# A change to a kernel

A Trainium2 kernel in raw Bass. Each change is traced through the code before it is run; then its result is given, and at the end why.

## The inputs

The reference program's inputs, by name, type and shape:

~~~text
r_items: int32 [2048]
r_users: int32 [2048]
r_history_users: int32 [2048, 100]
L0_rec_item_table: float32 [12500, 128]
L0_rec_user_table: float32 [62500, 128]
L0_rec_W1: float32 [384, 1024]
L0_rec_b1: float32 [1024]
L0_rec_g1: float32 [1024]
L0_rec_be1: float32 [1024]
L0_rec_a1: float32 [1]
L0_rec_W2: float32 [1024, 512]
L0_rec_b2: float32 [512]
L0_rec_g2: float32 [512]
L0_rec_be2: float32 [512]
L0_rec_a2: float32 [1]
L0_rec_W3: float32 [512, 1]
L0_rec_b3: float32 [1]
~~~

## The kernel

This version passes the check below. Parts that the changes do not touch are left out, as marked.

~~~python
import itertools
from contextlib import ExitStack
import concourse.bass as bass
from concourse import mybir
P = 128
F32 = mybir.dt.float32
I32 = mybir.dt.int32
ALU = mybir.AluOpType
ACT = mybir.ActivationFunctionType
AX_X = mybir.AxisListType.X
GROUP = 4
GROUPS = 4
RING = GROUP * GROUPS
MIN_SLOTS = 20
FIRST_SLOTS = RING + 4 * GROUP
TOP = 8
END_PARTS = ((0, 2), (2, 1), (3, 1))
OWN_SLOTS = 5
DICE_EPS = 0.001
BN_EPS = 1e-05
CHUNK = 256
FILLERS = (10, 8)
SIGNED = 6
def recommender_kernel(nc, items, users, history, item_table, user_table, W1, b1, g1, be1, a1,
                       W2, b2, g2, be2, a2, W3, b3, out):
    B, HIST = history.shape
    N_ITEM, D = item_table.shape
    N_USER = user_table.shape[0]
    D_IN, D1 = W1.shape
    D2 = W2.shape[1]
    TILES = B // P
    KX, M1, M2 = D_IN // P, D1 // P, D2 // P
    spans = [(0, P), (P, P)] + [(b, CHUNK) for b in range(CHUNK, B, CHUNK)]
    N_SPANS = len(spans)
    NARROW = 2
    DIRECT = 4
    QUARTER = 4 * P
    Z_DVE = 2
    FIRST = 2 * P
    Z_POOL = 1
    EARLY = 8
    LOW, HIGH = HIST // 2, HIST - MIN_SLOTS
    BINS = HIGH - LOW + 1
    LAST, LAST_ITEM = N_USER - 1, N_ITEM - 1
    SLOTS = TILES * HIST
    COLS = SLOTS + HIST + 2 * RING
    PAIRS = SLOTS // GROUP + TILES + 1
    assert D == P and D_IN == 3 * P and B % CHUNK == 0 and TILES * P == B
    assert CHUNK == 2 * P and N_USER % 2 == 0 and BINS * TILES <= 512 and 2 * TILES * TILES <= 512
    with ExitStack() as ctx:
        def sb(name, shape, dt=F32):
            return ctx.enter_context(nc.sbuf_tensor(name, shape, dt))
        def sem(name):
            return ctx.enter_context(nc.semaphore(name))
        h1 = sb("h1", [P, M1, B])
        w1 = sb("w1", [P, KX, D1])
        w2 = sb("w2", [P, M1, D2])
        wide = sb("wide", [P, 4 * B])
        work = sb("work", [P, 3 * M1 * CHUNK])
        WHOSE, OUT = HIST, HIST + 2
        ROW = HIST + 4
# ... lines 62 to 187 left out
        ps = ctx.enter_context(nc.psum_tensor("ps", [P, 8, 512], F32))
# ... lines 189 to 219 left out
        RING_W = 5
# ... lines 221 to 245 left out
        bins_summed = sem("bins_summed")
        places_found = sem("places_found")
        more_found = [sem(f"more_found{i}") for i in range(2)]
        more_used = [sem(f"more_used{i}") for i in range(2)]
        own_places_found = [sem(f"own_places_found{i}") for i in range(2)]
        whose_kept = sem("whose_kept")
        plan_ready = sem("plan_ready")
        par_turned = sem("par_turned")
        par_ready = sem("par_ready")
        own_placed = [sem(f"own_placed{i}") for i in range(2)]
        rows_placed = sem("rows_placed")
        tile_kept = sem("tile_kept")
        slot_no_made = sem("slot_no_made")
        turned = sem("turned")
        both_kept = sem("both_kept")
        top_found = sem("top_found")
        keys_cut = sem("keys_cut")
        sorted_out = sem("sorted_out")
        idx_ready = sem("idx_ready")
        landed = [sem(f"landed{j}") for j in range(RING)]
        arrived = sem("arrived")
        stream_over = sem("stream_over")
        user_set = sem("user_set")
        item_set = sem("item_set")
        user_kept = sem("user_kept")
        last_dotted = sem("last_dotted")
        last_weighed = sem("last_weighed")
        last_ready = sem("last_ready")
        multiplied = sem("multiplied")
        dotted = sem("dotted")
        scored = sem("scored")
        slot_scaled = sem("slot_scaled")
        rows_free = sem("rows_free")
        end_scaled = sem("end_scaled")
        end_multiplied = sem("end_multiplied")
        end_dotted = sem("end_dotted")
        end_scored = sem("end_scored")
        pair_summed = sem("pair_summed")
        pooled = sem("pooled")
        pooled_kept = sem("pooled_kept")
        l1_done = sem("l1_done")
        l1_kept = sem("l1_kept")
        stats_done = sem("stats_done")
        passed = sem("passed")
        aggregated = sem("aggregated")
        bn_rooted = [sem(f"bn_rooted{n}") for n in (1, 2)]
        bn_step = [sem(f"bn_step{n}") for n in (1, 2)]
        bn_ready = [sem(f"bn_ready{n}") for n in (1, 2)]
        normed_act = sem("normed_act")
        normed_other = sem("normed_other")
        normed_first = sem("normed_first")
        col_step = sem("col_step")
        col_summed = sem("col_summed")
        avg_ready = sem("avg_ready")
        dev_ready = sem("dev_ready")
        squared = sem("squared")
        first_squared = sem("first_squared")
        sq_step = sem("sq_step")
        sq_summed = sem("sq_summed")
        var_ready = sem("var_ready")
        rooted = sem("rooted")
        inverted = sem("inverted")
        arg_ready = sem("arg_ready")
        gated = sem("gated")
        dice_done = sem("dice_done")
        l2_done = sem("l2_done")
        l2_kept = sem("l2_kept")
        l2_stats_done = sem("l2_stats_done")
        z_normed = sem("z_normed")
        z_first = sem("z_first")
        z_pool = sem("z_pool")
        z_turned = sem("z_turned")
        z_weighted = sem("z_weighted")
        z_for_count = sem("z_for_count")
        z_counted = sem("z_counted")
        zw_pool = sem("zw_pool")
        means_turned = sem("means_turned")
        guessed = sem("guessed")
        var2_ready = sem("var2_ready")
        rooted2 = sem("rooted2")
        inv2_step = sem("inv2_step")
        arg2_ready = sem("arg2_ready")
        gated2 = sem("gated2")
# ... lines 329 to 335 left out
        N_CONSTS = 16
        IDS_FIXED_1, IDS_FIXED_2 = 6, 14
        BINS_READ = 29
        N_FIRST, N_IDENT = 2, 4
        def hold(eng, semaphore, value):
            if not isinstance(value, int):
                eng.wait_ge(semaphore, value)
                eng.sem_inc(passed, 1)
            elif value > 0:
                eng.wait_ge(semaphore, value)
        def end_of(eng, t):
            return eng.value_load(ends[0:1, t + 1:t + 2], min_val=MIN_SLOTS * (t + 1), max_val=HIST * (t + 1))
        def more_of(eng, i):
            return eng.value_load(more[0:1, i:i + 1], min_val=1, max_val=TILES - OWN_SLOTS)
        def chunk(c):
            return slice(spans[c][0], spans[c][0] + spans[c][1])
        def tiles_of(c):
            return range(spans[c][0] // P, (spans[c][0] + spans[c][1]) // P)
        def dev_of(c):
            return dev[c % 3][:, 0:M1 * spans[c][1]]
        def by_block(flat, m):
            return flat.rearrange("p (m b) -> p m b", m=m)
        def stats_of(c):
            return () if c == 0 else (0, slice(0, CHUNK)) if c == 1 else (c - 1, chunk(c))
        def by_other(c):
            return range(3, M1) if c == 0 else range(0, M1) if c in (2, 4) else range(5, M1) if c == 3 else range(M1 - 2, M1)
        def z_before(q):
            return 0 if q == 0 else 2 * (M2 - Z_DVE) if q == 1 else 2 * (M2 - Z_DVE) + M2 - Z_POOL + (q - 2) * M2
        def others(c):
            return sum(len(by_other(x)) for x in range(1, c + 1))
# ... lines 366 to 390 left out
        def _(pool):
# ... lines 392 to 422 left out
            def set_flags(i):
                pool.wait_ge(prep, (IDS_FIXED_1, IDS_FIXED_2)[i])
                nc.gpsimd.tensor_scalar(people[:, :, OUT + i], ids_fix[:, i * TILES:(i + 1) * TILES], float((LAST, LAST_ITEM)[i]), None,
                                        ALU.is_equal).then_inc(flags_set, 1)
            def gather_own(i, of, idx):
                nc.gpsimd.indirect_dma_start(of, None, (user_table, item_table)[i],
                                             bass.IndirectOffsetOnAxis(idx, 0)).then_inc(own_landed[i], 16)
# ... lines 430 to 441 left out
            def gather(q, j):
                s = q * GROUP + j
                nc.gpsimd.indirect_dma_start(rows[:, s, :], None, user_table,
                                             bass.IndirectOffsetOnAxis(slot_idx[:, s:s + 1], 0)).then_inc(landed[s], 16)
            def relay(q, count):
                for j in range(GROUP):
                    pool.wait_ge(landed[q * GROUP + j], count)
                    pool.sem_inc(arrived, 1)
            for q in range(GROUPS):
                pool.wait_ge(idx_ready, q + 1)
                for j in range(GROUP):
                    gather(q, j)
                    if q and j == GROUP - 2:
                        relay(q - 1, 16)
            pool.wait_ge(plan_ready, 1)
            rings = (end_of(pool, TILES - 1) >> 4) + 1
            assert RING == 16
            with pool.Fori(1, rings) as r:
                for q in range(GROUPS):
                    hold(pool, idx_ready, GROUPS * r + (q + 1))
                    hold(pool, rows_free, GROUPS * r + (q - GROUPS + 1))
                    for j in range(GROUP):
                        gather(q, j)
                        if j == GROUP - 2:
                            if q:
                                relay(q - 1, 16 * r + 16)
                            else:
                                relay(GROUPS - 1, 16 * r)
            relay(GROUPS - 1, 16 * rings)
            pool.sem_inc(stream_over, 1)
            pool.wait_ge(bn_ready[0], 1)
            def normalise(c):
                for k in by_other(c):
                    nc.gpsimd.tensor_scalar(h1[:, k, chunk(c)], h1[:, k, chunk(c)], scale1[:, k:k + 1],
                                            shift1[:, k:k + 1], ALU.mult, ALU.add).then_inc(normed_other, 1)
# ... lines 477 to 491 left out
            def invert_root(of):
# ... lines 493 to 496 left out
                for i in range(3):
# ... lines 498 to 503 left out
                    pool.wait_ge(guessed, 4 * i + 4)
                    nc.gpsimd.tensor_tensor(y, x, y, ALU.mult).then_inc(guessed if i < 2 else inv2_step, 1)
                pool.wait_ge(inv2_step, 2)
                pool.wait_ge(means_turned, 1)
                nc.gpsimd.tensor_tensor(minus_arg[:, of], minus_arg[:, of], y, ALU.mult).then_inc(arg2_ready, 1)
            for q in range(B // QUARTER):
                for k in range(M2):
                    if q == B // QUARTER - 1 and k == M2 // 2:
                        invert_root(slice(EARLY, TILES))
                    of = slice(q * QUARTER, (q + 1) * QUARTER)
                    if q == 0 and k < Z_DVE:
                        pool.wait_ge(z_first, Z_DVE + k + 1)
                    elif q == 0:
                        pool.wait_ge(z_normed, M2 - Z_DVE + (k - Z_DVE) + 1)
                    elif q == 1 and k >= M2 - Z_POOL:
                        pool.wait_ge(z_pool, 1)
                    else:
                        pool.wait_ge(z_normed, z_before(q) + k + 1)
                    nc.gpsimd.tensor_scalar(zw[:, k, of], h2[:, k, of], w3c[:, k:k + 1], ends_f[:, 0:1],
# ... lines 523 to 528 left out
        def _(dve):
# ... lines 530 to 532 left out
            def find_own(i, c, n, at):
# ... lines 534 to 549 left out
                dve.wait_ge(prep, at + 6)
                by_slot = slot_part.rearrange("p (s t) -> p s t", t=TILES)
                nc.vector.tensor_tensor(by_slot, own_slots[i], ids_fix[:, c].unsqueeze(1).to_broadcast(square), ALU.mult).then_inc(prep, 1)
                dve.wait_ge(prep, at + 7)
                nc.vector.tensor_reduce(own_sum[:, c], by_slot, AX_X, ALU.add).then_inc(prep, 1)
                dve.wait_ge(prep, at + 8)
                nc.vector.tensor_copy(own_idx[:, c], own_sum[:, c]).then_inc(own_found, 1)
# ... lines 557 to 604 left out
            def find_places(t, j, of=slice(0, M1)):
                shape = [P, of.stop - of.start, P]
                nc.vector.scalar_tensor_tensor(places[:, of, j, :],
                                               rank.rearrange("p (m j) -> p m j", j=2)[:, of, j].unsqueeze(2).to_broadcast(shape),
                                               -float(t * P), col_no[:, 0:P].unsqueeze(1).to_broadcast(shape),
                                               ALU.add, ALU.is_equal).then_inc(places_found, 1)
            def find_own_places(i, t):
                shape = [P, OWN_SLOTS, P]
                nc.vector.scalar_tensor_tensor(own_places[i], own_rank[:, i, 0:OWN_SLOTS].unsqueeze(2).to_broadcast(shape),
                                               -float(t * P), col_no[:, 0:P].unsqueeze(1).to_broadcast(shape),
                                               ALU.add, ALU.is_equal).then_inc(own_places_found[i], 1)
                with dve.Fori(0, own_more[i]) as s:
                    hold(dve, more_used[i], own_more[i] * t + s + 1)
                    nc.vector.scalar_tensor_tensor(more_places[i][:, :], own_rank[:, i, bass.ds(s + OWN_SLOTS, 1)].to_broadcast([P, P]),
                                                   -float(t * P), col_no[:, 0:P],
                                                   ALU.add, ALU.is_equal).then_inc(more_found[i], 1)
# ... lines 621 to 625 left out
            for i, c, n in both:
                by_slot = slot_part.rearrange("p (s t) -> p s t", t=TILES)
                nc.vector.tensor_tensor(by_slot, own_slots[i], rank_sb[:, :].unsqueeze(1).to_broadcast([P, TILES, TILES]), ALU.mult).then_inc(prep, 1)
                dve.wait_ge(prep, 35 + i)
                nc.vector.tensor_reduce(own_rank[:, i, :], by_slot, AX_X, ALU.add).then_inc(own_ranked, 1)
                dve.wait_ge(own_ranked, i + 1)
            def find_top(t, before):
                hold(dve, keys_cut, before)
                nc.vector.max(top[:, :], ranked[:, t % 2, 0:HIST]).then_inc(top_found, 1)
            def hand_top(col, before):
                hold(dve, top_found, before + 1)
                nc.vector.tensor_scalar(stream[:, bass.ds(col, TOP)], top[:, :], -1.0, float(LAST), ALU.mult, ALU.add).then_inc(sorted_out, 1)
            def cut_top(t, before):
                hold(dve, sorted_out, before + 1)
                of = ranked[:, t % 2, 0:HIST]
                nc.vector.match_replace(of, top[:, :], of, 0.0).then_inc(keys_cut, 1)
# ... lines 642 to 671 left out
            def slots_of(t):
                return dve.value_load(tile_slots[0:1, t:t + 1], min_val=MIN_SLOTS, max_val=HIST)
            def rounds_of(slots):
                return (slots + (TOP - 1)) >> 3
# ... lines 676 to 696 left out
            def layer1_stats(t):
                dve.wait_ge(l1_kept, M1 * (t + 1))
                for m in range(M1):
                    nc.vector.bn_stats(stats1[:, m, t, :], h1[:, m, t * P:(t + 1) * P]).then_inc(stats_done, 1)
# ... lines 701 to 721 left out
            def weigh_end(g, t, bound):
                for i, (j, n) in enumerate(END_PARTS):
                    hold(dve, arrived, g * GROUP + (j + n))
                    part = bass.ds(g * GROUP + (t * GROUP + j), n)
                    nc.vector.tensor_tensor(prod[:, j:j + n, :], rows[:, bass.ds((g & (GROUPS - 1)) * GROUP + j, n), :],
                                            user_now.unsqueeze(1).to_broadcast([P, n, D]), ALU.mult).then_inc(end_multiplied, 1)
                    dve.wait_ge(end_multiplied, i + 1)
                    nc.vector.tensor_reduce(raw[:, part], prod[:, j:j + n, :], AX_X, ALU.add).then_inc(end_dotted, 1)
                    dve.wait_ge(end_dotted, i + 1)
                    nc.vector.scalar_tensor_tensor(score[:, part], slot_no[:, bass.ds(g * GROUP + j, n)], bound, raw[:, part],
                                                   ALU.is_lt, ALU.mult).then_inc(end_scored, 1)
            sorted_before = [first_rounds]
            for t in range(TILES):
                last = t + 1 == TILES
                if t:
                    begin.append(dve.snap(begin[t] + next_slots))
                if t and not last:
                    next_slots = slots_of(t + 1)
                g0, g1 = begin[t] >> 2 if t else 0, begin[t + 1] >> 2
                assert GROUP == 4
                if t:
# ... lines 743 to 760 left out
                nc.vector.tensor_scalar(last_weight[:, :], last_score[:, :], left[:, t:t + 1], None,
                                        ALU.mult).then_inc(last_weighed, 1)
                if t and not last:
                    dve.wait_ge(tile_kept, 2 + t)
                    dve.wait_ge(rows_placed, 2 + t)
                if t and t + 2 < TILES:
                    find_places(t + 2, 0)
                def group(r):
                    if isinstance(r, int) and not t:
                        return r
                    return (dve.snap(r + g0) if t else r).with_bounds(max_val=HIST * (t + 1) // GROUP - 1)
                from_begin = ends_f[:, t:t + 1]
                if last:
# ... lines 774 to 783 left out
                    with dve.Fori(GROUPS, g1 - g0) as r:
                        weigh(group(r), t, ALU.is_ge, from_begin, True)
                elif t == 0:
                    rounds = rounds_of(next_slots)
                    sorted_before.append(sorted_before[t] + rounds)
                    for i in range(2):
                        weigh(group(i), t, ALU.is_ge, from_begin, True)
                        find_own_places(i, t + 1)
                        find_places(1, i)
                    take_parameters()
                    weigh(group(2), t, ALU.is_ge, from_begin, True)
                    weigh(group(3), t, ALU.is_ge, from_begin, True)
                    dve.wait_ge(tile_kept, 2)
                    dve.wait_ge(rows_placed, 2)
                    find_places(2, 0)
                    for i in range(2):
                        weigh(group(4 + i), t, ALU.is_ge, from_begin, True, i)
                    with dve.Fori(2, rounds) as r:
                        col = (r * TOP + begin[1]).with_bounds(max_val=COLS - TOP)
                        find_top(1, sorted_before[0] + r)
                        hand_top(col, sorted_before[0] + r)
                        cut_top(1, sorted_before[0] + r)
                    with dve.Fori(6, g1 - g0) as r:
                        weigh(group(r), t, ALU.is_ge, from_begin, True)
                else:
                    rounds = rounds_of(next_slots)
                    sorted_before.append(sorted_before[t] + rounds)
                    for i in range(2):
                        weigh(group(i), t, ALU.is_ge, from_begin, True, i)
                        find_own_places(i, t + 1)
                    with dve.Fori(2, rounds) as r:
                        weigh(group(r), t, ALU.is_ge, from_begin, True, r)
                    with dve.Fori(rounds, g1 - g0) as r:
                        weigh(group(r), t, ALU.is_ge, from_begin, True)
                if t + 2 < TILES:
                    find_places(t + 2, 1)
                if t and t + 1 < TILES:
                    layer1_stats(t - 1)
                if t < TILES - 1:
                    weigh(g1, t, ALU.is_lt, ends_f[:, t + 1:t + 2])
                else:
                    weigh_end(g1, t, ends_f[:, t + 1:t + 2])
            for m in range(M1):
                if m % 4 == 0:
                    dve.wait_ge(l1_done, 2 * (TILES - 1) + m // 4 + 1)
                nc.vector.bn_stats(stats1[:, m, TILES - 1, :], l1_ps[:, m, :]).then_inc(stats_done, 1)
            for m in range(M1):
                dve.wait_ge(stats_done, M1 * (TILES - 1) + m + 1)
                nc.vector.bn_aggr(mv_end[:, m, :], stats1[:, m, TILES - 2:TILES, :].rearrange("p t s -> p (t s)")).then_inc(bn_step[0], 1)
            n = 2 * M1 + 1
            dve.wait_ge(bn_step[0], n)
            share = 2.0 / TILES
            nc.vector.tensor_tensor(mv_end[:, :, 0], mv_end[:, :, 0], b1c, ALU.add).then_inc(bn_step[0], 1)
            nc.vector.scalar_tensor_tensor(bn_v[:, :], mv[:, :, 1], float(TILES - 2) / 2, mv_end[:, :, 1], ALU.mult, ALU.add).then_inc(bn_step[0], 1)
            dve.wait_ge(bn_step[0], n + 1)
            nc.vector.tensor_tensor(bn_m[:, :], mv[:, :, 0], mv_end[:, :, 0], ALU.subtract).then_inc(bn_step[0], 1)
            dve.wait_ge(bn_step[0], n + 3)
            nc.vector.scalar_tensor_tensor(bn_r[:, :], bn_m[:, :], 1.0 - share, bn_m[:, :], ALU.mult, ALU.mult).then_inc(bn_step[0], 1)
            nc.vector.scalar_tensor_tensor(bn_m[:, :], bn_m[:, :], 1.0 - share, mv_end[:, :, 0], ALU.mult, ALU.add).then_inc(bn_step[0], 1)
            dve.wait_ge(bn_step[0], n + 4)
            nc.vector.tensor_tensor(bn_v[:, :], bn_v[:, :], bn_r[:, :], ALU.add).then_inc(aggregated, 1)
            dve.wait_ge(bn_rooted[0], 1)
            nc.vector.reciprocal(bn_r[:, :], bn_s[:, :]).then_inc(bn_step[0], 1)
            dve.wait_ge(bn_step[0], n + 6)
            nc.vector.tensor_tensor(scale1[:, :], bn_r[:, :], g1c, ALU.mult).then_inc(bn_step[0], 1)
            dve.wait_ge(bn_step[0], n + 7)
            nc.vector.tensor_tensor(bn_m[:, :], bn_m[:, :], scale1[:, :], ALU.mult).then_inc(bn_step[0], 1)
            dve.wait_ge(bn_step[0], n + 8)
            nc.vector.tensor_tensor(shift1[:, :], be1c, bn_m[:, :], ALU.subtract).then_inc(bn_ready[0], 1)
            dve.wait_ge(l1_kept, M1 * TILES)
            dve.wait_ge(bn_ready[0], 1)
            for k in by_other(0):
                nc.vector.tensor_scalar(h1[:, k, chunk(0)], h1[:, k, chunk(0)], scale1[:, k:k + 1],
                                        shift1[:, k:k + 1], ALU.mult, ALU.add).then_inc(normed_first, 1)
            def center(c):
                w = spans[c][1]
                dve.wait_ge(avg_ready, c + 1)
                if c >= 3:
                    dve.wait_ge(dice_done, 2 * (c - 2))
                nc.vector.tensor_tensor(by_block(dev_of(c), M1), h1[:, :, chunk(c)],
                                        avg_ps[c % 2][:, 0:w].unsqueeze(1).to_broadcast([P, M1, w]),
                                        ALU.subtract).then_inc(dev_ready, 1)
            def halve_squares(c, first):
                w = spans[c][1]
                sq = by_block(dev_sq[:, 0:M1 * w], M1)
                if first:
                    dve.wait_ge(squared, c)
                    nc.vector.tensor_tensor(sq[:, 0:4, :], sq[:, 0:4, :], sq[:, 4:8, :], ALU.add).then_inc(sq_step, 1)
                else:
                    dve.wait_ge(sq_step, 2 * c - 1)
                    nc.vector.tensor_tensor(sq[:, 0:2, :], sq[:, 0:2, :], sq[:, 2:4, :], ALU.add).then_inc(sq_step, 1)
                    dve.wait_ge(sq_step, 2 * c)
                    dve.wait_ge(var_ready, c)
                    nc.vector.tensor_tensor(sq_sum[:, 0:w], sq[:, 0, :], sq[:, 1, :], ALU.add).then_inc(sq_summed, 1)
            def halve_blocks(c, first):
                w = spans[c][1]
                half = by_block(col_tree[:, 0:4 * w], 4)
                if first:
# ... lines 882 to 885 left out
                    nc.vector.tensor_tensor(half, h1[:, 0:4, chunk(c)], h1[:, 4:8, chunk(c)], ALU.add).then_inc(col_step, 1)
                else:
                    dve.wait_ge(col_step, 2 * (c - DIRECT) + 1)
                    nc.vector.tensor_tensor(half[:, 0:2, :], half[:, 0:2, :], half[:, 2:4, :], ALU.add).then_inc(col_step, 1)
# ... lines 890 to 893 left out
            def invert(c):
                w = spans[c][1]
                dve.wait_ge(rooted, c + 1)
                nc.vector.reciprocal(inv_ps[c % 2][:, 0:w], root[c % 2][:, 0:w]).then_inc(inverted, 1)
            def scale(c):
                w = spans[c][1]
                dve.wait_ge(inverted, c + 1)
                m = M1 if c else M1 // 2
                for k in range(0, M1, m):
                    of = by_block(dev_of(c), M1)[:, k:k + m, :]
                    nc.vector.tensor_tensor(of, of, inv_ps[c % 2][:, 0:w].unsqueeze(1).to_broadcast([P, m, w]),
                                            ALU.mult).then_inc(arg_ready, 1)
            def mix(c):
                if c == 0:
                    dve.wait_ge(par_ready, 6)
                for half in (slice(0, 4), slice(4, M1)):
                    dve.wait_ge(gated, c + 2 if c else half.stop // 4)
                    nc.vector.scalar_tensor_tensor(h1[:, half, chunk(c)], by_block(dev_of(c), M1)[:, half, :], over[:, 0:1],
                                                   h1[:, half, chunk(c)], ALU.add, ALU.mult).then_inc(dice_done, 1)
            def count_chunk(c):
                at, users_at = stats_of(c)
                dve.wait_ge(l2_kept, M2 * (c + 1))
                for k in range(M2):
                    nc.vector.bn_stats(stats2[:, k, at, :], h2[:, k, users_at]).then_inc(l2_stats_done, 1)
# ... lines 918 to 963 left out
            for users_at, k in itertools.product((slice(0, FIRST), slice(FIRST, QUARTER)), range(Z_DVE)):
                of = h2[:, k, users_at]
                nc.vector.tensor_scalar(of, of, scale2[:, k:k + 1], shift2[:, k:k + 1], ALU.mult, ALU.add).then_inc(z_first, 1)
            def count(t):
                dve.wait_ge(z_for_count, t + 1)
                nc.vector.bn_stats(stats3[:, t, :], counted_ps[t % 3]).then_inc(z_counted, 1)
            def aggregate(t):
                dve.wait_ge(z_counted, t + 1)
                nc.vector.bn_aggr(mv3[:, t, :], stats3[:, t, :]).then_inc(bn_step[1], 1)
            def spread(of):
                dve.wait_ge(bn_step[1], M2 + 3 + of.stop)
                nc.vector.tensor_scalar(var2[:, of], mv3[:, of, 1], float(D2), D2 * DICE_EPS,
                                        ALU.mult, ALU.add).then_inc(var2_ready, 1)
            def make_args(of, before):
                dve.wait_ge(inv2_step, before)
                nc.vector.scalar_tensor_tensor(minus_arg[:, of], mv3[:, of, 0], -1.0, inv2[:, of],
                                               ALU.mult, ALU.mult).then_inc(arg2_ready, 1)
            def sum_up(t):
                dve.wait_ge(gated2, t + 1)
                dve.wait_ge(z_weighted, t + 1)
                nc.vector.scalar_tensor_tensor(gate[:, t, :], gate[:, t, :], over[:, 1:2], weighted_ps[t % RING_W],
                                               ALU.add, ALU.mult, accum_out=y_sum[:, t:t + 1]).then_inc(y_summed, 1)
            first, later = slice(0, EARLY), slice(EARLY, TILES)
            for t in range(EARLY):
                count(t)
                if t:
                    aggregate(t - 1)
            aggregate(EARLY - 1)
            spread(first)
            for t in range(EARLY, TILES):
                if t == TILES - QUARTER // P:
                    dve.wait_ge(rooted2, 1)
                    nc.vector.reciprocal(inv2[:, first], root2[:, first]).then_inc(inv2_step, 1)
                    make_args(first, 1)
                count(t)
                if t > EARLY:
                    aggregate(t - 1)
# ... lines 1001 to 1011 left out
        def _(act):
# ... lines 1013 to 1019 left out
                nc.scalar.activation(hist_sign[i], hist_raw[:, half], ACT.Sign, scale=2.0,
                                     bias=ones[:, 0:1]).then_inc(signs_made, 1)
            act.wait_ge(hist_fixed, 1)
            for t in range(SIGNED):
                of = slice(t * HIST, (t + 1) * HIST)
                nc.scalar.activation(is_last[:, of], hist_fix[:, of], ACT.Sign, scale=-1.0, bias=edge_no[:, 0:1],
                                     accum_out=sign_sum[:, t:t + 1]).then_inc(signs_summed, 1)
            for i, half in enumerate(halves):
                act.wait_ge(hist_fixed, i + 1)
                nc.scalar.activation(hist_low[:, half], hist_fix[:, half], ACT.Relu, scale=-1.0,
                                     bias=half_no[:, 0:1]).then_inc(keys_low, 1)
            for i, half in enumerate(halves):
                act.wait_ge(keys_low, i + 1)
                nc.scalar.activation(people[:, i * M1:(i + 1) * M1, 0:HIST],
                                     hist_low[:, half].rearrange("p (t h) -> p t h", h=HIST), ACT.Relu, scale=-1.0,
                                     bias=last_no[:, 0:1]).then_inc(keys_fixed, 1)
            def keep_rows(t):
                act.wait_ge(rows_placed, t + 1)
                if t >= 2:
                    act.wait_ge(user_kept, t - 1)
                    act.wait_ge(item_set, t - 1)
                nc.scalar.activation(ranked[:, t % 2, :], rows_ps, ACT.Copy).then_inc(tile_kept, 1)
                nc.scalar.activation(whose[:, t, :], rows_ps[:, WHOSE:WHOSE + 2], ACT.Copy).then_inc(whose_kept, 1)
            keep_rows(0)
            act.wait_ge(most_ready, 1)
            for i in range(2):
                with act.Fori(0, more_of(act, i)) as s:
                    hold(act, own_landed[i], s * 16 + (OWN_SLOTS + 1) * 16)
                    nc.scalar.activation(own_rows[i][:, bass.ds(s + OWN_SLOTS, 1), :], next_row[:, i, :], ACT.Copy).then_inc(own_moved[i], 1)
            act.wait_ge(last_loaded, 32)
            act.wait_ge(plan_ready, 1)
            begin = [0]
            def keep_layer1(t, first):
                act.wait_ge(l1_done, 2 * t + first // 4 + 1)
                if t == TILES - 1:
                    act.wait_ge(stats_done, M1 * t + first + 4)
                for m in range(first, first + 4):
                    nc.scalar.activation(h1[:, m, t * P:(t + 1) * P], l1_ps[:, m, :], ACT.Identity,
                                         bias=b1c[:, m:m + 1]).then_inc(l1_kept, 1)
            def scale_rows(g, t, after):
                by_slot = t == TILES - 1 and after is end_scaled
                if not by_slot:
                    hold(act, scored, g + (t + 1))
                for j in range(GROUP):
                    if by_slot:
                        act.wait_ge(end_scored, END_PARTS.index(max(part for part in END_PARTS if part[0] <= j)) + 1)
                    if j == 0:
                        hold(act, pair_summed, g + (t + 1))
                    nc.scalar.activation(scaled[:, j, :], rows[:, bass.ds((g & (GROUPS - 1)) * GROUP + j, 1), :], ACT.Copy,
                                         scale=score[:, bass.ds(g * GROUP + (t * GROUP + j), 1)]).then_inc(
                                             slot_scaled if j < GROUP - 1 else after, 1)
            for t in range(TILES):
                begin.append(end_of(act, t))
                g0, g1 = begin[t] >> 2 if t else 0, begin[t + 1] >> 2
                act.wait_ge(last_weighed, t + 1)
                if t:
                    act.wait_ge(pooled, t)
                nc.scalar.activation(last_scaled[:, :], last_row[:, :], ACT.Copy,
                                     scale=last_weight[:, 0:1]).then_inc(last_ready, 1)
                for i in range(3):
                    scale_rows(g0 + i, t, rows_free)
                    if i == 0:
                        act.wait_ge(turned, t + 1)
                        nc.scalar.activation(both_T[:, :], turn_ps, ACT.Copy).then_inc(both_kept, 1)
                    elif t:
                        keep_layer1(t - 1, 4 * i - 4)
                    elif i == 1:
                        keep_rows(1)
                with act.Fori(g0 + 3, g1) as g:
                    scale_rows(g, t, rows_free)
                if t + 2 < TILES:
                    keep_rows(t + 2)
                scale_rows(g1, t, end_scaled)
                if t == 0:
                    act.wait_ge(par_ready, 2)
                act.wait_ge(pooled, t + 1)
                nc.scalar.activation(pooled_T[:, :], pooled_ps, ACT.Copy).then_inc(pooled_kept, 1)
            act.wait_ge(dried, 1)
            nc.scalar.activation(root_dry[:, :], ones[:, 0:1], ACT.Sqrt)
            keep_layer1(TILES - 1, 0)
            keep_layer1(TILES - 1, 4)
            act.wait_ge(aggregated, 1)
            act.wait_ge(slot_no_made, 4)
            nc.scalar.activation(bn_s[:, :], bn_v[:, :], ACT.Sqrt, bias=bn_eps[:, 0:1], scale=2.0 / TILES).then_inc(bn_rooted[0], 1)
            act.wait_ge(bn_ready[0], 1)
            def normalise(c):
                for k in range(M1):
                    if k not in by_other(c):
                        nc.scalar.activation(h1[:, k, chunk(c)], h1[:, k, chunk(c)], ACT.Identity,
                                             bias=shift1[:, k:k + 1], scale=scale1[:, k:k + 1]).then_inc(normed_act, 1)
            def take_root(c):
                w = spans[c][1]
                act.wait_ge(var_ready, c + 1)
                if c >= 2:
                    act.wait_ge(inverted, c - 1)
                nc.scalar.activation(root[c % 2][:, 0:w], var_ps[:, 0:w], ACT.Sqrt, bias=var_eps[:, 0:1]).then_inc(rooted, 1)
            def square(c):
                if c > 1:
                    act.wait_ge(sq_summed, c - 1)
                elif c:
                    act.wait_ge(var_ready, 1)
                else:
                    act.wait_ge(stream_over, 1)
                act.wait_ge(dev_ready, c + 1)
                n = M1 * spans[c][1]
                if c:
                    nc.scalar.activation(dev_sq[:, 0:n], dev_of(c), ACT.Square).then_inc(squared, 1)
                else:
                    for half in (slice(0, n // 2), slice(n // 2, n)):
                        nc.scalar.activation(dev_sq[:, half], dev_of(c)[:, half], ACT.Square).then_inc(first_squared, 1)
            def open_gate(c):
                n = M1 * spans[c][1] // (1 if c else 2)
                for k in range(1 if c else 2):
                    act.wait_ge(arg_ready, c + 2 if c else k + 1)
                    of = dev_of(c)[:, k * n:(k + 1) * n]
                    nc.scalar.activation(of, of, ACT.Sigmoid).then_inc(gated, 1)
            def keep_layer2(c):
                w = spans[c][1]
                for k in range(M2):
                    act.wait_ge(l2_done, 2 * c + k // 2 + 1)
                    nc.scalar.activation(h2[:, k, chunk(c)], l2_ps[c % 2][:, k, 0:w], ACT.Identity,
                                         bias=b2c[:, k:k + 1], scale=rest[:, 0:1]).then_inc(l2_kept, 1)
# ... lines 1142 to 1166 left out
            def normalise_z(k, of):
                nc.scalar.activation(h2[:, k, of], h2[:, k, of], ACT.Identity, bias=shift2[:, k:k + 1],
                                     scale=scale2[:, k:k + 1]).then_inc(z_normed, 1)
# ... lines 1170 to 1173 left out
            for q in range(1, B // QUARTER):
                for k in range(M2 - Z_POOL if q == 1 else M2):
                    normalise_z(k, slice(q * QUARTER, (q + 1) * QUARTER))
            act.wait_ge(var2_ready, 1)
            nc.scalar.activation(root2[:, 0:EARLY], var2[:, 0:EARLY], ACT.Sqrt).then_inc(rooted2, 1)
            for t in range(TILES):
                if t == 0 or t == EARLY:
                    act.wait_ge(arg2_ready, 1 if t == 0 else 2)
                act.wait_ge(z_turned, t + 1)
                nc.scalar.activation(gate[:, t, :], turned_ps[t % 2], ACT.Sigmoid, bias=minus_arg[:, t:t + 1],
                                     scale=inv2[:, t:t + 1]).then_inc(gated2, 1)
        @block.tensor
        def _(pe):
            pe.wait_ge(consts_made, N_IDENT)
            pe.wait_ge(slots_counted, 2)
            for i in range(2):
                upto = ids_upto[:, (i + 1) * TILES - 1:(i + 1) * TILES]
                mm = nc.tensor.transpose(most_ps[:, i, :], upto, ident[:, :])
            mm.then_inc(most_turned, 1)
            pe.wait_ge(consts_made, N_CONSTS)
            def warm_up(count):
                for _ in range(count):
                    nc.tensor.matmul(filler_ps, ident[:, :], not_before[:, :], start=True, stop=True)
            pe.wait_ge(hist_fixed, 2)
# ... lines 1198 to 1203 left out
            def place_keys(t, j):
                if t:
                    pe.wait_ge(places_found, 2 * t + 3 + j)
                if j == 0 and t:
                    pe.wait_ge(tile_kept, t)
                    pe.wait_ge(whose_kept, t)
                for m in range(M1):
                    if t == 0 and m % 4 == 0:
                        pe.wait_ge(places_found, 2 * j + m // 4 + 1)
                    mm = nc.tensor.matmul(rows_ps, places[:, m, j, :], people[:, 2 * m + j, :],
                                          start=(j == 0 and m == 0), stop=(j == 1 and m == M1 - 1), skip_group_check=True)
                if j == 1:
                    mm.then_inc(rows_placed, 1)
            def place_own(i, t):
                pe.wait_ge(own_places_found[i], t + 1)
                if t == 0:
                    hold(pe, own_moved[i], own_more[i] + 1)
                elif i == 0:
                    pe.wait_ge(user_kept, t)
                    pe.wait_ge(item_set, t)
                of = own_ps[:, i * D:(i + 1) * D]
                def first(s):
                    return nc.tensor.matmul(of, own_places[i][:, s, :], own_rows[i][:, s, :], start=(i == 0 and s == 0),
                                            stop=(i == 1 and s == OWN_SLOTS - 1), skip_group_check=True)
                first(0)
                with pe.Fori(0, own_more[i]) as s:
                    hold(pe, more_found[i], own_more[i] * t + s + 1)
                    nc.tensor.matmul(of, more_places[i][:, :], own_rows[i][:, bass.ds(s + OWN_SLOTS, 1), :], start=False, stop=False,
                                     skip_group_check=True).then_inc(more_used[i], 1)
                for s in range(1, OWN_SLOTS):
                    mm = first(s)
                mm.then_inc(own_placed[i], 1)
            for used in more_used:
                pe.sem_inc(used, 1)
            pe.wait_ge(keys_fixed, 2)
            pe.wait_ge(flags_set, 2)
            place_keys(0, 0)
            place_keys(0, 1)
            own_more = [more_of(pe, i) for i in range(2)]
            place_own(0, 0)
            pe.wait_ge(par_loaded, 16 * 7)
            nc.tensor.transpose(par_ps, par_rows[:, :], ident[0:n_par, 0:n_par]).then_inc(par_turned, 1)
            place_own(1, 0)
            pe.wait_ge(w1_loaded, 16)
            pe.wait_ge(plan_ready, 1)
            begin = [0]
            pe.sem_inc(pair_summed, 1)
            def keep_busy(count):
                for _ in range(count):
                    nc.tensor.matmul(idle_ps, ident[:, :], ident[:, :], start=True, stop=True)
            def layer1_own(t, blocks):
                if blocks.start == 0:
                    pe.wait_ge(both_kept, t + 1)
                if t:
                    pe.wait_ge(l1_kept, M1 * (t - 1) + blocks.stop)
                for m in blocks:
                    for k, of in ((0, P), (2, 0)):
                        nc.tensor.matmul(l1_ps[:, m, :], w1[:, k, m * P:(m + 1) * P], both_T[:, of:of + P],
                                         start=(k == 0 and m == blocks.start), stop=False, skip_group_check=True)
            def layer1_pooled(t):
                pe.wait_ge(pooled_kept, t + 1)
                for m in range(M1):
                    mm = nc.tensor.matmul(l1_ps[:, m, :], w1[:, 1, m * P:(m + 1) * P], pooled_T[:, :],
                                          start=False, stop=True, skip_group_check=True)
                    if m % 4 == 3:
                        mm.then_inc(l1_done, 1)
            def add_rows(g, t, end):
                for j in range(GROUP):
                    if j < GROUP - 1:
                        hold(pe, slot_scaled, g * (GROUP - 1) + (t * (GROUP - 1) + j + 1))
                    elif end:
                        pe.wait_ge(end_scaled, t + 1)
                    else:
                        hold(pe, rows_free, g + 1)
                    mm = nc.tensor.matmul(pooled_ps, scaled[:, j, :], ident[:, :], start=False, stop=False,
                                          skip_group_check=True)
                mm.then_inc(pair_summed, 1)
            for t in range(TILES):
                begin.append(end_of(pe, t))
                g0, g1 = begin[t] >> 2 if t else 0, begin[t + 1] >> 2
                pe.wait_ge(last_ready, t + 1)
                if t:
                    pe.wait_ge(pooled_kept, t)
                nc.tensor.matmul(pooled_ps, last_scaled[:, :], ident[:, :], start=True, stop=False,
                                 skip_group_check=True)
                add_rows(g0, t, False)
                pe.wait_ge(user_kept, t + 1)
                pe.wait_ge(item_set, t + 1)
                if t:
                    pe.wait_ge(both_kept, t)
                nc.tensor.transpose(turn_ps[:, 0:P], own[:, 0, :], ident[:, :])
                nc.tensor.transpose(turn_ps[:, P:2 * P], own[:, 1, :], ident[:, :]).then_inc(turned, 1)
                if t + 1 < TILES:
                    place_own(0, t + 1)
                if t:
                    layer1_pooled(t - 1)
                add_rows(g0 + 1, t, False)
                if t + 1 < TILES:
                    place_own(1, t + 1)
                if t == 0:
                    place_keys(1, 0)
                    place_keys(1, 1)
                elif t + 2 < TILES:
                    place_keys(t + 2, 0)
                add_rows(g0 + 2, t, False)
                layer1_own(t, range(0, 4))
                add_rows(g0 + 3, t, False)
                if t == 0:
                    place_keys(2, 0)
                layer1_own(t, range(4, M1))
                with pe.Fori(g0 + 4, g1) as g:
                    add_rows(g, t, False)
                if t + 2 < TILES:
                    place_keys(t + 2, 1)
                if t == TILES - 1:
                    keep_busy(8)
                add_rows(g1, t, True)
                pe.wait_ge(pair_summed, g1 + (t + 2))
                pe.sem_inc(pooled, 1)
            layer1_pooled(TILES - 1)
            keep_busy(20)
            pe.wait_ge(w2_loaded, 16)
            pe.wait_ge(slot_no_made, 4)
            pe.wait_ge(l1_kept, M1 * TILES)
            def product(c, o):
                w = spans[c][1]
                if o == 0 and c >= 2:
                    pe.wait_ge(l2_kept, M2 * (c - 1))
                for k in range(M1):
                    if o == 0 and k % 4 == 0:
                        pe.wait_ge(dice_done, 2 * c + k // 4 + 1)
                    mm = nc.tensor.matmul(l2_ps[c % 2][:, o, 0:w], w2[:, k, o * P:(o + 1) * P], h1[:, k, chunk(c)],
                                          start=(k == 0), stop=(k == M1 - 1))
                if o % 2:
                    mm.then_inc(l2_done, 1)
            def average(c, blocks):
                w = spans[c][1]
                if c >= 2:
                    pe.wait_ge(dev_ready, c - 1)
                for k in blocks:
                    if k in by_other(c):
                        pe.wait_ge(normed_other if c else normed_first, (others(c - 1) if c else 0) + k - by_other(c).start + 1)
                    else:
                        pe.wait_ge(normed_act, sum(M1 - len(by_other(x)) for x in range(c)) + k + 1)
                    mm = nc.tensor.matmul(avg_ps[c % 2][:, 0:w], mean_of1[:, :], h1[:, k, chunk(c)],
                                          start=(k == 0), stop=(k == M1 - 1))
                if blocks.stop == M1:
                    mm.then_inc(avg_ready, 1)
            def average_sum(c):
                pe.wait_ge(dev_ready, c - 1)
                pe.wait_ge(col_summed, c - DIRECT + 1)
                nc.tensor.matmul(avg_ps[c % 2][:, 0:spans[c][1]], mean_of1[:, :], col_sum[:, 0:spans[c][1]],
                                 start=True, stop=True).then_inc(avg_ready, 1)
            def variance(c):
                w = spans[c][1]
                if c:
                    pe.wait_ge(rooted, c)
                    pe.wait_ge(sq_summed, c)
                    mm = nc.tensor.matmul(var_ps[:, 0:w], ones[:, :], sq_sum[:, 0:w], start=True, stop=True)
                else:
                    for k in range(M1):
                        if k % 4 == 0:
                            pe.wait_ge(first_squared, k // 4 + 1)
                        mm = nc.tensor.matmul(var_ps[:, 0:w], ones[:, :], dev_sq[:, k * w:(k + 1) * w],
                                              start=(k == 0), stop=(k == M1 - 1))
                mm.then_inc(var_ready, 1)
            average(0, range(M1))
            average(1, range(M1))
# ... lines 1372 to 1389 left out
            def turn_to_count(t):
                if t * P == FIRST:
                    pe.wait_ge(z_first, 2 * Z_DVE)
                    pe.wait_ge(z_normed, z_before(1))
                elif t == 0:
                    pe.wait_ge(z_first, Z_DVE)
                    pe.wait_ge(z_normed, M2 - Z_DVE)
                elif t % (QUARTER // P) == 0:
                    if t * P == QUARTER:
                        pe.wait_ge(z_pool, Z_POOL)
# ... lines 1400 to 1402 left out
                for k in range(M2):
                    mm = nc.tensor.transpose(counted_ps[t % 3][:, k * P:(k + 1) * P], h2[:, k, t * P:(t + 1) * P], ident[:, :])
                mm.then_inc(z_for_count, 1)
            def turn(t):
                if t >= 2:
                    pe.wait_ge(gated2, t - 1)
                for k in range(M2):
                    mm = nc.tensor.transpose(turned_ps[t % 2][:, k * P:(k + 1) * P], h2[:, k, t * P:(t + 1) * P], ident[:, :])
                mm.then_inc(z_turned, 1)
            def turn_weighted(t):
                pe.wait_ge(zw_pool, M2 * (t * P // QUARTER + 1))
                if t >= RING_W:
                    pe.wait_ge(y_summed, t - RING_W + 1)
                elif t >= 3:
                    pe.wait_ge(z_counted, max(u for u in range(TILES) if u % 3 == t - 2) + 1)
                for k in range(M2):
                    mm = nc.tensor.transpose(weighted_ps[t % RING_W][:, k * P:(k + 1) * P], zw[:, k, t * P:(t + 1) * P], ident[:, :])
                mm.then_inc(z_weighted, 1)
            def move_home(t):
                if t < TILES - 1:
                    pe.wait_ge(y_moved, t + 1)
                else:
                    pe.wait_ge(last_moved, 1)
                mm = nc.tensor.matmul(y_ps, back[:, t, :], y_placed[:, t, :], start=(t == 0), stop=(t == TILES - 1),
                                      skip_group_check=True)
                if t == TILES - 1:
                    mm.then_inc(y_home, 1)
            pe.wait_ge(l2_kept, M2 * (N_SPANS - 1))
            for _ in range(18):
# ... lines 1432 to 1450 left out
_INS = ['r_items', 'r_users', 'r_history_users', 'L0_rec_item_table', 'L0_rec_user_table', 'L0_rec_W1', 'L0_rec_b1',
        'L0_rec_g1', 'L0_rec_be1', 'L0_rec_a1', 'L0_rec_W2', 'L0_rec_b2', 'L0_rec_g2', 'L0_rec_be2', 'L0_rec_a2',
        'L0_rec_W3', 'L0_rec_b3']
_OUTS = [((2048, 1), 'float32')]
def kernel(**inputs):
# ... lines 1456 to 1461 left out
    for name in _INS:
        a = _np.ascontiguousarray(inputs[name])
        arrays[f"in_{name}_dram"] = a
        args.append(nc.dram_tensor(f"in_{name}_dram", a.shape, _mybir.dt.from_np(a.dtype), kind="ExternalInput").ap())
    for i, (shape, dtype) in enumerate(_OUTS):
        dt = _mybir.dt.from_np(_np.dtype(dtype))
        args.append(nc.dram_tensor(f"out_{i}_dram", shape, dt, kind="ExternalOutput").ap())
# ... lines 1469 to 1473 left out
~~~

## The check

Each version is built for the chip and then run in the instruction-level simulator with its race detector on. The run must end, and the outputs must be finite and agree with the reference within bounds. A version can fail by a data race, a semaphore race, a deadlock, NaN or inf, wrong values, a read of memory that it has not written, or a refusal by the build. The simulator fills memory that was never written with NaN and refuses most reads of bytes that still belong to an earlier tile.

## Change 1, to the kernel above

~~~diff
--- before.py
+++ after.py
@@ -14,7 +14,7 @@
 MIN_SLOTS = 20
 FIRST_SLOTS = RING + 4 * GROUP
 TOP = 8
-END_PARTS = ((0, 2), (2, 1), (3, 1))
+END_PARTS = ((0, 2), (2, 1))
 OWN_SLOTS = 5
 DICE_EPS = 0.001
 BN_EPS = 1e-05
@@ -284,6 +284,7 @@
         pooled = sem("pooled")
         pooled_kept = sem("pooled_kept")
         l1_done = sem("l1_done")
+        l1_half = sem("l1_half")
         l1_kept = sem("l1_kept")
         stats_done = sem("stats_done")
         passed = sem("passed")
@@ -825,6 +826,8 @@
                     weigh_end(g1, t, ends_f[:, t + 1:t + 2])
             for m in range(M1):
                 if m % 4 == 0:
+                    dve.wait_ge(l1_half, m // 4 + 1)
+                elif m % 4 == 2:
                     dve.wait_ge(l1_done, 2 * (TILES - 1) + m // 4 + 1)
                 nc.vector.bn_stats(stats1[:, m, TILES - 1, :], l1_ps[:, m, :]).then_inc(stats_done, 1)
             for m in range(M1):
@@ -1058,9 +1061,10 @@
                                          bias=b1c[:, m:m + 1]).then_inc(l1_kept, 1)
             def scale_rows(g, t, after):
                 by_slot = t == TILES - 1 and after is end_scaled
+                count = GROUP - 1 if by_slot else GROUP
                 if not by_slot:
                     hold(act, scored, g + (t + 1))
-                for j in range(GROUP):
+                for j in range(count):
                     if by_slot:
                         act.wait_ge(end_scored, END_PARTS.index(max(part for part in END_PARTS if part[0] <= j)) + 1)
                     if j == 0:
@@ -1267,8 +1271,10 @@
                                           start=False, stop=True, skip_group_check=True)
                     if m % 4 == 3:
                         mm.then_inc(l1_done, 1)
+                    elif m % 4 == 1 and t == TILES - 1:
+                        mm.then_inc(l1_half, 1)
             def add_rows(g, t, end):
-                for j in range(GROUP):
+                for j in range(GROUP - 1 if end and t == TILES - 1 else GROUP):
                     if j < GROUP - 1:
                         hold(pe, slot_scaled, g * (GROUP - 1) + (t * (GROUP - 1) + j + 1))
                     elif end:
@@ -1316,10 +1322,11 @@
                 if t + 2 < TILES:
                     place_keys(t + 2, 1)
                 if t == TILES - 1:
-                    keep_busy(8)
+                    keep_busy(3)
                 add_rows(g1, t, True)
                 pe.wait_ge(pair_summed, g1 + (t + 2))
                 pe.sem_inc(pooled, 1)
+            keep_busy(1)
             layer1_pooled(TILES - 1)
             keep_busy(20)
             pe.wait_ge(w2_loaded, 16)
~~~

### Trace

**Step 1. Hunks in order.**
- `END_PARTS` loses `(3, 1)`. This touches `weigh_end` (prod, raw, score, `end_multiplied`, `end_dotted`, `end_scored`) and the index in `scale_rows`.
- New semaphore `l1_half`.
- DVE's last-tile `bn_stats` loop over `l1_ps` waits on `l1_half` at m = 0, 4 and on `l1_done` at m = 2, 6.
- ACT `scale_rows`: three slots instead of four for the last tile's end group. This touches `scaled`, `slot_scaled` and `end_scaled`.
- PE `layer1_pooled`: on the last tile, m = 1 and m = 5 increment `l1_half`.
- PE `add_rows`: three slots for the last tile's end group.
- `keep_busy(8)` becomes `keep_busy(3)`, and `keep_busy(1)` is added before the last `layer1_pooled`. Both write `idle_ps`.

**Step 2. Is slot 3 of the last end group ever needed?** `g1 = begin[t + 1] >> 2`, and the end group holds slots 4·g1 to 4·g1+3. The bound is `ends_f[:, t + 1:t + 2]` with `ALU.is_lt`. For end = 4·g1 + r, r is 0 to 3, so only j < r has weight 1. With r = 3, j = 0, 1, 2 count and j = 3 is masked. With r = 0 none count. Dropping j = 3 removes a term of weight zero every time, so the values stay.

**Step 3. Do the DVE counts still match ACT?** `weigh_end` makes i = 0 (j = 0, n = 2), waiting `arrived` for g·4+2, and i = 1 (j = 2, n = 1), waiting for g·4+3. `end_scored` ends at 2. ACT at j = 0 takes part (0,2), index 0, and waits for 1. At j = 1 it is the same. At j = 2 the maximum is (2,1), index 1, so it waits for 2. Score columns 0 to 2 of the group are written before ACT reads them, and column 3 is not read in `scale_rows`. This closes for the printed users.

**Step 4. Does anyone wait for the increment of `end_scaled` that is gone?** ACT's increment goes to `slot_scaled if j < GROUP - 1 else after`. On the last end group j = 0, 1, 2 all go to `slot_scaled`, so `end_scaled` stops at TILES - 1 = 15. PE's `pe.wait_ge(end_scaled, t + 1)` runs only at j = 3, which is now skipped for t = 15. At t = 14 it wants 15, which is met. `slot_scaled`: before the last end group ACT has made 3·(g1 + 15), and PE waits for `g * 3 + (45 + j + 1)`, that is +1, +2, +3. All are met by exactly those three copies.

**Step 5. Does `pair_summed` still reach its target?** PE seeds it with 1. Each `add_rows` gives one increment from its last matmul. Tile t covers g0 to g1 inclusive, so the total after tile t is 1 + (g1 + 1 + t) = g1 + t + 2, the value waited for. In the shortened loop `mm` is the j = 2 matmul, so the increment remains and follows the others in program order. No hang here.

**Step 6. Is a wait for a gather lost?** Slot 3's `arrived` is no longer awaited by DVE, yet Pool still relays everything and then does `pool.sem_inc(stream_over, 1)`. The ring also gathers groups beyond g1 when g1 & 3 is below 3, and DVE never awaited those. A visible writer of `dev_sq`, ACT's `square` at c == 0, waits for `stream_over`. The buffer aliases are left out, so nothing is concluded from them.

**Step 7. Can the filler matmuls damage an accumulator?** `keep_busy` uses `start=True` on `idle_ps`. The old `keep_busy(8)` ran while `pooled_ps` was accumulating and after `layer1_own(15, ...)` had opened the `l1_ps` groups. By the Trainium skill's PSUM page, a first-matmul flag clears the bits of the whole bank in the quadrants written, so had `idle_ps` shared either bank, the sums would already have been broken. `keep_busy(1)` now runs while ACT may read `pooled_ps`. The same reasoning puts them in different banks. This closes.

**Step 8. In which bank is each block of `l1_ps`?** Its definition is left out, but its use settles it. `layer1_own` sets `start=(k == 0 and m == blocks.start)`, so start falls on m = 0 and m = 4 alone. On tile 1, blocks 1, 2, 3 have bits set from tile 0. Without start they would add to old sums unless m = 0's start clears them, which needs the same 2 KiB bank. Each block is 128 fp32 = 512 bytes, and four blocks are 2048 bytes, one bank. So m = 0 to 3 share one bank and m = 4 to 7 the next.

**Step 9. What does the new wait permit?** PE in `layer1_pooled(15)` issues m = 0, then m = 1 with `mm.then_inc(l1_half, 1)`, then m = 2, m = 3 with `l1_done`, m = 4, m = 5 with `l1_half`, m = 6, m = 7 with `l1_done`. No PE wait lies between them. On DVE, `dve.wait_ge(l1_half, 1)` releases `bn_stats` on `l1_ps[:, 0, :]` and `l1_ps[:, 1, :]`. Blocks 0 and 1 are complete, so the bytes themselves are right. At that moment PE starts m = 2, writing columns 256 to 383 of the same bank on all 128 partitions, then m = 3. Does anything hold PE back until DVE has read? There is no `stats_done` wait in `layer1_pooled`, and `l1_done` is awaited by DVE only before m = 2. The read of blocks 0 and 1 and the writes of blocks 2 and 3 are unordered. The second half repeats this: `l1_half` = 2 releases reads of m = 4, 5 while PE writes m = 6, 7.

**Step 10. Do disjoint columns excuse it?** The Trainium skill's PSUM page states that a TensorE write and a VectorE read in one bank and quadrant collide even at disjoint columns, with no hardware arbitration. The old wait every four blocks released a bank only after its last write. Beside it, ACT's `act.wait_ge(stats_done, M1 * t + first + 4)` keeps ACT from reading a bank until DVE is through with it, so the ordering is by bank there too. The new wait breaks that between PE and DVE.

**Step 11. Is `l1_half` itself sound?** One engine increments it, in order, to 1 and 2, and one waits for 1 and 2. `l1_done` keeps its targets 31 and 32. There is no semaphore fault or hang.

**Step 12. Weighing.** The three-slot end group is sound in values and counts. The half-bank release leaves DVE's `bn_stats` of blocks 0 and 1 unordered with PE's matmuls into blocks 2 and 3 of the same bank, and PE issues those matmuls directly after the increment. The conflict should arise on practically every schedule. The expected first failure is a data race reported as a PSUM bank conflict.

Verdict before the run: it fails with a data race (chance of passing: 8 in 100).

### Result

The version failed with a data race.

~~~text
PsumBankConflict: PSUM bank conflict (core 0): DVE READ(ps) and the earlier PE WRITE(ps) both use PSUM bank 2, partitions 0-31, and nothing orders them: the earlier instruction is PE instruction #1394 and engine DVE is only synchronized with PE instructions through #1392.
Prior Instruction I-18297 :  PE Matmult out=[dt.float32@ps_set+1408:[[4096, 128], [1, 128]]] in=[dt.float32@pooled_T_set:[[128, 128], [1, 128]], dt.float32@w1_set+1408:[[3072, 128], [1, 128]]] start_tensor_calc=False stop_tensor_calc=True tile_size=(128, 128) tile_position=(0, 0)  update:S[l1_done]++1
Current Instruction I-7568 : DVE BNStats wait:S[l1_half]>=1 out=[dt.float32@stats1_set+90:[[768, 128], [1, 6]]] in=[dt.float32@ps_set+1024:[[4096, 128], [1, 128]]]  update:S[stats_done]++1
~~~

## Trying a fix

Steps 9 and 10 found it. `ps_set+1024` is block 0, read after `l1_half`; `ps_set+1408` is block 3, PE #1394, same bank 2. `l1_half` covers only #1392. DVE must wait for each bank's last write, `l1_done`; both halves of the loop need this.

~~~diff
--- before.py
+++ after.py
@@ -285,5 +285,4 @@
         pooled_kept = sem("pooled_kept")
         l1_done = sem("l1_done")
-        l1_half = sem("l1_half")
         l1_kept = sem("l1_kept")
         stats_done = sem("stats_done")
@@ -827,6 +826,4 @@
             for m in range(M1):
                 if m % 4 == 0:
-                    dve.wait_ge(l1_half, m // 4 + 1)
-                elif m % 4 == 2:
                     dve.wait_ge(l1_done, 2 * (TILES - 1) + m // 4 + 1)
                 nc.vector.bn_stats(stats1[:, m, TILES - 1, :], l1_ps[:, m, :]).then_inc(stats_done, 1)
@@ -1272,6 +1269,4 @@
                     if m % 4 == 3:
                         mm.then_inc(l1_done, 1)
-                    elif m % 4 == 1 and t == TILES - 1:
-                        mm.then_inc(l1_half, 1)
             def add_rows(g, t, end):
                 for j in range(GROUP - 1 if end and t == TILES - 1 else GROUP):
~~~

DVE again enters each bank only after PE's write of block 3 or 7, at `l1_done` 31 and 32; nothing else counts `l1_half`. The three-slot end group and shorter fillers stay. The remaining risk is a fault hidden until now: a left-out line that counts `end_scaled` or `end_scored`, or a buffer that shares bytes with slot 3 of the rows, whose arrival DVE no longer awaits. The printed counts close, so a pass is likely. Chance of passing: 88 in 100.

The patched version passed the check.

The run confirms that waiting on `l1_done` before each bank's first block closes the reported conflict; the patched version was not run on a chip. It cures the fault with no more order than the bank rule needs. It gives up the early start on half a bank. The three-slot end group and the shorter fillers stay and passed together; no run tested either alone. No other printed place needs mending.

## Why change 1 failed

The deciding rule is that two engines must be ordered by PSUM bank and quadrant, not by bytes. The run's message states the bank rule, and the PSUM page of the Trainium skill supports it for the chip: a TensorE write and a VectorE read in one bank and quadrant collide even at disjoint columns, unarbitrated, with error 1004 and mostly wrong data read. A chip would be harmed wherever the two overlap in time. Before the change, the wait on `l1_done` at m = 0 and m = 4 protected these reads.

The trace in hindsight. Steps 8 to 10 decided it, and their findings hold.

Step 9 has one false phrase: "`l1_done` is awaited by DVE only before m = 2". The loop of the failing version waits on it at m = 2 and at m = 6, for 31 and 32. The finding is unaffected.

The patched version keeps the three-slot end group, `keep_busy(3)` and `keep_busy(1)`. Its pass agrees with steps 2 to 7, though no run tested these hunks one by one. Step 6 left the buffer aliases open, and the passing run reported no fault from them. The second-half conflict, m = 4 and 5 against 6 and 7, follows from the code but is not in the message.

To carry over. When a wait on matmul output is moved to an earlier block, check which other blocks share the PSUM bank and whether PE still writes them. Finished bytes are not enough for a VectorE read while TensorE writes the same bank and quadrant.
